# A change to a kernel

A Trainium2 kernel in Tile for eight cores. Each change is traced through the code before it is run; then its result is given, and at the end why.

## The inputs

From the reference program:

~~~python
kernel_name = 'mk_xattn_ffn_d1_seqx_r8_37946d'
~~~

The reference program's inputs, by name, type and shape, before any split over the cores:

~~~text
x: bfloat16 [32, 64, 128]
ctx_1024: bfloat16 [32, 64, 128]
L0_xattn_Wq: bfloat16 [128, 128]
L0_xattn_bq: bfloat16 [128]
L0_xattn_Wk: bfloat16 [128, 128]
L0_xattn_bk: bfloat16 [128]
L0_xattn_Wv: bfloat16 [128, 128]
L0_xattn_bv: bfloat16 [128]
L0_xattn_Wo: bfloat16 [128, 128]
L0_xattn_bo: bfloat16 [128]
L0_ffn_router_w: bfloat16 [8, 128]
L0_ffn_router_b: bfloat16 [8]
L0_ffn_w1: bfloat16 [8, 512, 128]
L0_ffn_b1: bfloat16 [8, 512]
L0_ffn_w2: bfloat16 [8, 128, 512]
L0_ffn_b2: bfloat16 [8, 128]
L0_ffn_ln_w: bfloat16 [128]
L0_ffn_ln_b: bfloat16 [128]
~~~

## The kernel

This version passes the check below.

~~~python
import math
from concourse import mybir
from concourse.bass import Dst, RemoteDMATransfer
from concourse.libnrt import (
    PhysicalAddress,
    get_dma_mask_from_physical,
    logical_to_physical_core_id,
)
BF = mybir.dt.bfloat16
F32 = mybir.dt.float32
I32 = mybir.dt.int32
U32 = mybir.dt.uint32
ALU = mybir.AluOpType
ACTF = mybir.ActivationFunctionType
AX = mybir.AxisListType
ET = mybir.EngineType
CORES = ("core_a", "core_b", "hbm")
GROUPS = [list(range(8))]
SHIFT = 1.0 / 16.0
def input_shard_spec():
    return {
        "x": (CORES, None, None),
        "ctx_1024": (CORES, None, None),
        "L0_ffn_w1": ("core_a", ("core_b", "hbm"), None),
        "L0_ffn_b1": ("core_a", ("core_b", "hbm")),
        "L0_ffn_w2": ("core_a", None, ("core_b", "hbm")),
    }
def kernel(tc, ins, outs):
    nc = tc.nc
    with (
        tc.sbuf_pool(name="const", bufs=1) as cp,
        tc.sbuf_pool(name="gp", bufs=16) as gp,
        tc.psum_pool(name="ps", bufs=1) as ps,
    ):
        every = cp.tile([128, 8, 2, 128], BF, name="every")
        wall = [cp.tile([128, 8, 2, 2, 128], BF, name=f"wall{q}") for q in range(2)]
        _body(tc, ins, outs[0], cp, gp, ps, every, wall)
def _row(ap):
    return ap.rearrange("(a d) -> a d", a=1)
ORDER = """
warm:P warm:P warm:P warm:P warm:P warm:P bn0:V warm:P warm:P cwm:G ag0:V ctxT:P:pc@0 idf:V pw0:G wkT:P:pwk@1
cenc:V wqT:P:pwq@2 ctxTc:A warm:P wT0c:V warm:P evm:G wT1c:A warm:P xh0:V pk00:P:pk00@0 bn1:V pk01:P:pk01@1
px0:P:px0@2 k400:A pk11:P:pk11@3 ag1:V pk10:P:pk10@4 k402:V xT0:A w1T:P:pw1@5 pw1:G k412:A k401:V k403:A
k410:V q0:P:pq0@2 ctxDg:G k413:A wvT:P:pwv@0 xh1:V w2T:P:pw2@6 qT0:A k411:V w1Tc:A px1:P:px1@3 ent:G wvc:V
sc00:P:s00@2 sc01:P:s01@4 sc03:P:s03@1 xT1:V b1m:P:pw1c@0 wsh1:A rd03:V q1:P:pq1@3 cen:P rd00:V sc02:P:s02@5
qT1:A wsh0:A rd01:V mm03:P mm00:P sc12:P:s12@3 rd02:V vbm0:G sc11:P:s11@6 ex03:A mm01:P sh0:G ex00:A rd11:V
va0:P:pv0@0 mm02:P ex01:A rd12:V sc10:P:s10@1 vbm1:G sc13:P:s13@2 ex02:A pt00:P:ppt00@4 rd10:V vo0:A
pt01:P:ppt01@5 rd13:V po00:A mm11:P mm10:P po01:V mm12:P mm13:P ex11:A av00:P:u0@4 ex10:A av01:P rw:P:prw@5
ex12:A va1:P:pv1@6 rc0:V ex13:A woT:P:pwo@1 an0:V pt10:P:ppt10@0 vo1:A woc:V at0:P:pa0@4 pt11:P:ppt11@2 po10:A
atc0:V xi0:P:x10@6 warm:P po11:V wo0:P av10:P:u1@0 bs0:V av11:P xi1:P:x11@2 ba0:V rc1:V warm:P bp0:A warm:P
xc0:V warm:P warm:P warm:P an1:V gtab:A dg0:V h20:V at1:P:pa1@0 ph0:P:ph0@4 atc1:V hs0:V pz0:P:pz0@1 wo1:P
up00:P:hh00@4 bs1:V rwc:A hT0:A xb0:V up01:P:hh01@7 ba1:V ge00:A pl0:P:pl0@1 up04:P:hh04@6 bp1:G lg0:V
up02:P:hh02@5 ge01:A mx0:V up03:P:hh03@4 dd0:V ix0:V ge02:A h21:V up06:P:hh06@1 xf0:G dn00:P:py00@7 eh0:V
ge03:A ph1:P:ph1@0 xb1:V up05:P:hh05@5 em0:G hs1:V dn01:P:py01@3 th0:A ge04:A hT1:V dn02:P:py02@4 cw0:V
pl1:P:pl1@0 ge05:A cq0:G up07:P:hh07@2 mi00:V up10:P:hh10@6 lg1:V ge06:A mx1:V cT0:P:ct0@7 mi01:V
up12:P:hh12@5 dd1:G ix1:V dn03:P:py03@0 ge07:A cc0:V xf1:G mi02:V up11:P:hh11@1 eh1:G th1:A b20:P:b20@7 ge10:A
dn04:P:py04@3 mi03:V dn05:P:py05@2 ge11:A em1:G dn06:P:py06@4 ba20:V dn10:P:py10@6 cw1:V ge12:A mi04:V
up13:P:hh13@7 cq1:G mi10:V dn11:P:py11@1 ge13:A mi05:V cT1:P:ct1@3 dn12:P:py12@5 mi11:V dn07:P:py07@6 cc1:A
mi06:V up14:P:hh14@2 mi12:V b21:P:b21@3 up15:P:hh15@1 mi07:V ge14:A dn13:P:py13@4 ba21:V up16:P:hh16@5 cb0:V
ge15:A mi13:V dn14:P:py14@2 ca0:V up17:P:hh17@3 ge16:A mi14:V cp0:G dn15:P:py15@1 t10:V ge17:A dn16:P:py16@5
mi15:V ob0:V dn17:P:py17@3 mi16:V sd0:G mi17:V cb1:V ca1:V t11:V cp1:G ob1:V sd1:G
"""
def _tok(ap):
    return ap.rearrange("b s d -> (b s) d").rearrange("(c p) d -> p c d", p=128)
def _tok2(ap):
    return ap.rearrange("b s d -> (b s) d").rearrange("(c i j) d -> c j i d", c=2, j=2)
def _body(tc, ins, out, cp, gp, ps, every, wall):
    nc = tc.nc
    V, S, G, T, SP = nc.vector, nc.scalar, nc.gpsimd, nc.tensor, nc.sync
    def sb(name, shape, dt=F32):
        return cp.tile([128, *shape], dt, name=name)
    xt = sb("xt", [2, 128], BF)
    ctxt = sb("ctxt", [2, 128], BF)
    wn = sb("wn", [4, 128], BF)
    w1n = sb("w1n", [4, 128], BF)
    w2n = sb("w2n", [4, 128], BF)
    rows = sb("rows", [3, 128], BF)
    b1r = sb("b1r", [512], BF)
    rwn = cp.tile([8, 128], BF, name="rwn")
    rbb = sb("rbb", [8], BF)
    b2z = sb("b2z", [128], BF)
    lnw = sb("lnw", [128], BF)
    lnb = sb("lnb", [128], BF)
    iot = sb("iot", [128], I32)
    pid4 = sb("pid4", [4], I32)
    j4 = sb("j4", [4], I32)
    i8 = sb("i8", [8], I32)
    i8f = sb("i8f", [8])
    mh = sb("mh", [1])
    sel = sb("sel", [128], BF)
    selb1 = sb("selb1", [128], BF)
    idb = sb("idb", [128], BF)
    idf = sb("idf", [128])
    cen = sb("cen", [128], BF)
    msk = sb("msk", [4])
    st = sb("st", [2, 9])
    mv = sb("mv", [2, 2])
    rs = sb("rs", [2])
    xh = sb("xh", [2, 128], BF)
    lnv = sb("lnv", [2])
    sv = sb("sv", [2, 4, 4, 64], BF)
    vbd = [sb(f"vbd{c}", [2, 8, 18], BF) for c in range(2)]
    att = sb("att", [2, 128], BF)
    rden = sb("rden", [2, 16])
    cwp = sb("cwp", [2, 8])
    cwb = sb("cwb", [2, 128], BF)
    ctxD = sb("ctxD", [4, 2, 64], BF)
    ctxT = sb("ctxT", [256], BF)
    wT = sb("wT", [4, 128], BF)
    w1T = sb("w1T", [512], BF)
    k4 = sb("k4", [4, 256], BF)
    xT = sb("xT", [2, 128], BF)
    qT = sb("qT", [2, 128], BF)
    wsh = sb("wsh", [2, 2, 2, 128], BF)
    negm = sb("negm", [2, 4, 4], BF)
    p = sb("p", [2, 4, 256], BF)
    pT = sb("pT", [2, 8, 128], BF)
    attT = sb("attT", [2, 128], BF)
    rwT = sb("rwT", [8])
    st2 = sb("st2", [2, 9])
    mv2 = sb("mv2", [2, 2])
    rs2 = sb("rs2", [2])
    h2 = sb("h2", [2, 128])
    hT = sb("hT", [2, 128])
    xc = sb("xc", [128], BF)
    dg = sb("dg", [128], BF)
    hs = sb("hs", [2, 128], BF)
    lg = sb("lg", [2, 8])
    mx = sb("mx", [2, 8])
    ix = sb("ix", [2, 8], U32)
    ixf = sb("ixf", [2, 2])
    dd = sb("dd", [2])
    th = sb("th", [2])
    eh = sb("eh", [2, 2, 8])
    em = sb("em", [2, 8])
    es = sb("es", [2, 8])
    cwT = sb("cwT", [2, 128], BF)
    x1b = sb("x1b", [2, 128])
    acc = sb("acc", [2, 128])
    st3 = sb("st3", [2, 9])
    mv3 = sb("mv3", [2, 2])
    rs3 = sb("rs3", [2])
    t1 = sb("t1", [2, 128])
    ob = sb("ob", [2, 128], BF)
    def head():
        S.preload_act_table_set("natural_log_exp_and_others")
        SP.dma_start(out=xt[:, 0, :], in_=_tok2(ins["x"][:])[0])
        SP.dma_start(out=ctxt[:], in_=ins["ctx_1024"][:].rearrange("b s d -> (b s) d").rearrange("(p c) d -> p c d", c=2))
        G.dma_start(wn[:, 0, :], ins["L0_xattn_Wk"][:])
        SP.dma_start(out=wn[:, 1, :], in_=ins["L0_xattn_Wq"][:])
        SP.dma_start(out=xt[:, 1, :], in_=_tok2(ins["x"][:])[1])
        SP.dma_start(out=w1n[:], in_=ins["L0_ffn_w1"][:].rearrange("e f h -> (e f) h").rearrange("(p j) h -> p j h", j=4))
        SP.dma_start(out=w2n[:], in_=ins["L0_ffn_w2"][:].rearrange("e h f -> (e h) f").rearrange("(p j) f -> p j f", j=4))
        SP.dma_start(out=wn[:, 2, :], in_=ins["L0_xattn_Wv"][:])
        SP.dma_start(out=wn[:, 3, :], in_=ins["L0_xattn_Wo"][:])
        G.iota(iot[:], pattern=[[1, 128]], base=0, channel_multiplier=-1)
        G.iota(pid4[:], pattern=[[0, 4]], base=0, channel_multiplier=1)
        G.iota(j4[:], pattern=[[1, 4]], base=0, channel_multiplier=0)
        G.iota(i8[:], pattern=[[1, 8]], base=0, channel_multiplier=0)
        V.memset(rows[:].rearrange("p k d -> p (k d)").bitcast(F32), 0.0)
        V.memset(b1r[:].bitcast(F32), 0.0)
        V.memset(mh[:], -0.5)
        for stat, eps in ((st, 1e-5), (st2, 1e-5), (st3, 1e-12)):
            G.memset(stat[:, :, 6:8], 0.0)
            G.memset(stat[:, :, 8:9], 128 * eps)
        V.memset(sel[:].bitcast(F32), 0.0)
        V.memset(sel[0:1, :], 1.0)
        V.memset(selb1[:].bitcast(F32), 0.0)
        V.memset(selb1[0:1, :], 1.0 / (128.0 * SHIFT))
        V.tensor_scalar(idb[:], iot[:], 0.0, None, ALU.is_equal)
        V.tensor_scalar(pid4[:], pid4[:], 3, 3, ALU.logical_shift_right, ALU.bitwise_and)
        V.tensor_tensor(msk[:], pid4[:], j4[:], ALU.is_equal)
        G.dma_start(rows[0:1, 0, :], _row(ins["L0_xattn_bq"][:]))
        G.dma_start(b1r[0:1, :].rearrange("a (e f) -> a e f", e=4), ins["L0_ffn_b1"][:].rearrange("(a e) f -> a e f", a=1))
        V.tensor_copy(i8f[:], i8[:])
        V.memset(b2z[:].bitcast(F32), 0.0)
        SP.dma_start(out=rows[0:1, 1, :], in_=_row(ins["L0_xattn_bv"][:]))
        SP.dma_start(out=rows[0:1, 2, :], in_=_row(ins["L0_xattn_bo"][:]))
        SP.dma_start(out=rwn[:], in_=ins["L0_ffn_router_w"][:])
        SP.dma_start(out=rbb[:], in_=_row(ins["L0_ffn_router_b"][:]).to_broadcast([128, 8]))
        SP.dma_start(out=b2z[0:8, :], in_=ins["L0_ffn_b2"][:])
        SP.dma_start(out=lnw[:], in_=_row(ins["L0_ffn_ln_w"][:]).to_broadcast([128, 128]))
        SP.dma_start(out=lnb[:], in_=_row(ins["L0_ffn_ln_b"][:]).to_broadcast([128, 128]))
    shapes = {
        "pc": ([2, 128], BF), "pwk": ([128], BF), "pk": ([128], F32), "pwq": ([128], BF), "px": ([128], BF),
        "pq": ([128], F32), "s": ([4, 64], F32), "pw1": ([4, 128], BF), "pw1c": ([512], F32), "pw2": ([4, 128], BF),
        "pwv": ([128], BF), "pwo": ([128], BF), "pv": ([2, 128], F32), "ppt": ([4, 128], BF), "u": ([16, 9], F32), "pa": ([128], BF),
        "x1": ([128], F32), "ph": ([128], F32), "pz": ([128], F32), "prw": ([8], BF), "pl": ([8], F32), "ct": ([128], BF),
        "b2": ([128], F32), "hh": ([4, 128], F32), "py": ([128], F32), "wu": ([128], F32),
    }
    B = {}
    gg = {}
    def alloc(name, bank):
        shape, dt = shapes[name] if name in shapes else shapes[name.rstrip("0123456789")] if name[:2] not in ("x1", "b2") else shapes[name[:2]]
        B[name] = ps.tile([128, *shape], dt, name=name, tag=f"b{bank}")
    def copy(eng, out, src):
        S.copy(out, src) if eng is S else V.tensor_copy(out, src)
    steps = {}
    def step(name):
        def put(f):
            steps[name] = f
        return put
    def transposes(tile, srcs, ident):
        for i, src in enumerate(srcs):
            T.transpose(tile[:, i, :], src, ident)
    def interleaved(ap):
        return ap.rearrange("p j q -> p q j")
    def warm(e):
        T.matmul(B["wu"][:], idb[:], idb[:], start=True, stop=True, skip_group_check=True)
    steps["warm"] = warm
    def power(c, out, src):
        def f(e):
            if e is G:
                G.tensor_tensor(out[:, c : c + 1], src[:, c, 1:2], mh[:], ALU.pow)
            else:
                S.activation(lnv[:, c : c + 1], src[:, c, 1:2], ACTF.Ln)
                S.activation(out[:, c : c + 1], lnv[:, c : c + 1], ACTF.Exp, scale=-0.5)
        return f
    steps["ctxT"] = lambda e: transposes(B["pc"], [ctxt[:, c, :] for c in range(2)], idb[:])
    steps["ctxTc"] = lambda e: copy(e, ctxT[:].rearrange("p (q j) -> p q j", j=2), interleaved(B["pc"][:]))
    steps["wkT"] = lambda e: T.transpose(B["pwk"][:], wn[:, 0, :], idb[:])
    steps["wT0c"] = lambda e: copy(e, wT[:, 0, :], B["pwk"][:])
    steps["wqT"] = lambda e: T.transpose(B["pwq"][:], wn[:, 1, :], idb[:])
    steps["wT1c"] = lambda e: copy(e, wT[:, 1, :], B["pwq"][:])
    steps["idf"] = lambda e: V.tensor_scalar(idf[:], iot[:], 0.0, None, ALU.is_equal)
    steps["cenc"] = lambda e: V.tensor_scalar(cen[:], idf[:], -1.0 / 128.0, None, ALU.add)
    def project_keys(c, k):
        T.matmul(B[f"pk{c}{k}"][:], wT[:, 0, :], ctxT[:, 128 * c : 128 * c + 128], start=True, stop=True)
    def keys(e, c, j):
        dst, src, sc = k4[:, j, 128 * c : 128 * c + 128], B[f"pk{c}{j // 2}"][:], msk[:, j : j + 1]
        if e is S:
            S.activation(dst, src, ACTF.Copy, scale=sc)
        else:
            V.tensor_scalar(dst, src, sc, None, ALU.mult)
    for c in range(2):
        for k in range(2):
            steps[f"pk{c}{k}"] = lambda e, c=c, k=k: project_keys(c, k)
        for j in range(4):
            steps[f"k4{c}{j}"] = lambda e, c=c, j=j: keys(e, c, j)
    steps["w1T"] = lambda e: transposes(B["pw1"], [w1n[:, j, :] for j in range(4)], idb[:])
    steps["w1Tc"] = lambda e: copy(e, w1T[:].rearrange("p (q j) -> p q j", j=4), interleaved(B["pw1"][:]))
    steps["b1m"] = lambda e: T.matmul(B["pw1c"][:], selb1[:], b1r[:], start=True, stop=False)
    steps["cen"] = lambda e: T.matmul(B["pw1c"][:], cen[:], w1T[:], start=False, stop=True)
    steps["wsh0"] = lambda e: copy(e, wsh[:, :, 0], B["pw1c"][:].rearrange("p (q i f) -> p q i f", q=2, i=2))
    steps["w2T"] = lambda e: transposes(B["pw2"], [w2n[:, j, :] for j in range(4)], idb[:])
    steps["wsh1"] = lambda e: copy_w2(e)
    steps["wvT"] = lambda e: T.transpose(B["pwv"][:], wn[:, 2, :], idb[:])
    steps["wvc"] = lambda e: copy(e, wT[:, 2, :], B["pwv"][:])
    steps["woT"] = lambda e: T.transpose(B["pwo"][:], wn[:, 3, :], idb[:])
    steps["woc"] = lambda e: copy(e, wT[:, 3, :], B["pwo"][:])
    def copy_w2(e):
        src = B["pw2"][:].rearrange("p j (q i f) -> p q i f j", q=2, i=2)
        for q in range(2):
            copy(e, wsh[:, q, 1].rearrange("p i (f j) -> p i f j", j=4), src[:, q])
    steps["rw"] = lambda e: T.transpose(B["prw"][:], rwn[:], idb[0:8, 0:8])
    steps["rwc"] = lambda e: copy(e, rwT[:], B["prw"][:])
    steps["ctxDg"] = lambda e: G.tensor_copy(
        ctxD[:], ctxT[:].rearrange("p (b t) -> p b t", b=4).unsqueeze(2).to_broadcast([128, 4, 2, 64])
    )
    steps["evm"] = lambda e: G.memset(every[:].rearrange("p r j d -> p (r j d)").bitcast(F32), 0.0)
    steps["cwm"] = lambda e: G.memset(cwb[:].rearrange("p c d -> p (c d)").bitcast(F32), 0.0)
    steps["gtab"] = lambda e: S.preload_act_table(ACTF.Gelu)
    def vzero(c):
        G.memset(vbd[c][:].rearrange("p b r d -> p (b r d)").bitcast(F32), 0.0)
        G.memset(vbd[c][0:64, :, :, 8:9], 1.0)
        G.memset(vbd[c][64:128, :, :, 17:18], 1.0)
    def query(c):
        T.matmul(B[f"pq{c}"][:], wT[:, 1, :], xT[:, c, :], start=True, stop=False)
        T.matmul(B[f"pq{c}"][:], rows[:, 0, :], sel[:], start=False, stop=True)
    def scores(c, g):
        for q0 in range(0, 128, 32):
            t0 = c * 128 + (q0 // 32 % 2) * 64
            T.matmul(
                B[f"s{c}{g}"][q0 : q0 + 32],
                qT[32 * g : 32 * g + 32, c, q0 : q0 + 32],
                k4[32 * g : 32 * g + 32, :, t0 : t0 + 64],
                start=True,
                stop=True,
                skip_group_check=True,
            )
    def maxima(e, c, g):
        src = B[f"s{c}{g}"] if e is V else sv[:, c, g]
        e.tensor_reduce(negm[:, c, g, :], src[:] if e is V else src, AX.X, ALU.max, negate=True)
    def shift(c, g):
        T.matmul(
            B[f"s{c}{g}"][:],
            idb[:],
            negm[:, c, g, :].unsqueeze(2).to_broadcast([128, 4, 64]),
            start=False,
            stop=True,
            skip_group_check=True,
        )
    def expo(c, g):
        S.activation(p[:, c, g, :], B[f"s{c}{g}"][:].rearrange("p j k -> p (j k)"), ACTF.Exp, scale=1.0 / math.sqrt(8.0))
    def values(c):
        pv = B[f"pv{c}"]
        for b in range(2):
            T.matmul(pv[:, b, :], ctxD[:, 2 * c + b, :, :].rearrange("p r t -> p (r t)"), wT[:, 2, :], start=True, stop=False)
            T.matmul(pv[:, b, :], sel[:], rows[:, 1, :], start=False, stop=True)
    def values_out(e, c):
        for j2 in range(2):
            src = B[f"pv{c}"][64 * j2 : 64 * j2 + 64].rearrange("p b (r j d) -> p (b r) j d", j=2, d=8)[:, :, j2, :]
            copy(e, vbd[c][64 * j2 : 64 * j2 + 64].rearrange("p b r d -> p (b r) d")[:, :, 9 * j2 : 9 * j2 + 8], src)
    def ptrans(c, h):
        transposes(B[f"ppt{c}{h}"], [p[:, c, r // 2, 128 * (r % 2) : 128 * (r % 2) + 128] for r in range(4 * h, 4 * h + 4)], idb[:])
    def av(c, h):
        u = B[f"u{c}"]
        for r in range(4 * h, 4 * h + 4):
            for q0 in range(0, 128, 32):
                T.matmul(u[q0 : q0 + 32, 2 * r : 2 * r + 2, :], pT[:, c, r, q0 : q0 + 32], vbd[c][:, q0 // 32 % 2, r, :], start=True, stop=True)
    def x1_init(c):
        T.matmul(B[f"x1{c}"][:], idb[:], xt[:, c, :], start=True, stop=False)
        T.matmul(B[f"x1{c}"][:], sel[:], rows[:, 2, :], start=False, stop=False)
    order = [(q, e, a) for q in range(2) for e in range(2 * q, 2 * q + 2) for a in range(2)]
    def up(c, n):
        q, e, a = order[n]
        for k in range(4):
            T.matmul(B[f"hh{c}{n}"][:, k, :], wall[q][:, 4 * a + k, 0, e - 2 * q, :], hs[:, c, :], start=True, stop=True)
    def gelu(c, n):
        gg[c, n] = gp.tile([128, 4, 128], BF, name="gg")
        S.activation(gg[c, n][:], B[f"hh{c}{n}"][:], ACTF.Gelu)
    def down(c, n):
        q, e, a = order[n]
        for k in range(4):
            T.matmul(B[f"py{c}{n}"][:], gg[c, n][:, k, :], wall[q][:, 4 * a + k, 1, e - 2 * q, :], start=(k == 0), stop=(k == 3))
    def mix(c, n):
        q, e, a = order[n]
        ex = 4 * a + e
        base = h2 if n == 0 else acc
        V.scalar_tensor_tensor(acc[:, c, :], B[f"py{c}{n}"][:], cwp[:, c, ex : ex + 1], base[:, c, :], ALU.mult, ALU.add)
    def one_hot(e, c):
        for k in range(2):
            e.tensor_scalar(eh[:, c, k, :], i8f[:], ixf[:, c, k : k + 1], 0.5, ALU.is_equal, ALU.mult)
    def half_sums(e, c):
        e.tensor_tensor(em[:, c, :], eh[:, c, 0, :], eh[:, c, 1, :], ALU.subtract)
        e.tensor_tensor(es[:, c, :], eh[:, c, 0, :], eh[:, c, 1, :], ALU.add)
    def attention_steps(c):
        s = steps
        s[f"bn{c}"] = lambda e: V.bn_stats(st[:, c, 0:6], xt[:, c, :])
        s[f"ag{c}"] = lambda e: V.bn_aggr(mv[:, c, :], st[:, c, :])
        s[f"pw{c}"] = power(c, rs, mv)
        s[f"xh{c}"] = lambda e: V.tensor_scalar(xh[:, c, :], xt[:, c, :], mv[:, c, 0:1], rs[:, c : c + 1], ALU.subtract, ALU.mult)
        s[f"px{c}"] = lambda e: T.transpose(B[f"px{c}"][:], xh[:, c, :], idb[:])
        s[f"xT{c}"] = lambda e: copy(e, xT[:, c, :], B[f"px{c}"][:])
        s[f"q{c}"] = lambda e: query(c)
        s[f"qT{c}"] = lambda e: copy(e, qT[:, c, :], B[f"pq{c}"][:])
        for g in range(4):
            s[f"sc{c}{g}"] = lambda e, g=g: scores(c, g)
            s[f"rd{c}{g}"] = lambda e, g=g: maxima(e, c, g)
            s[f"sv{c}{g}"] = lambda e, g=g: copy(e, sv[:, c, g], B[f"s{c}{g}"][:])
            s[f"mm{c}{g}"] = lambda e, g=g: shift(c, g)
            s[f"ex{c}{g}"] = lambda e, g=g: expo(c, g)
        s[f"vbm{c}"] = lambda e: vzero(c)
        s[f"va{c}"] = lambda e: values(c)
        s[f"vo{c}"] = lambda e: values_out(e, c)
        for h in range(2):
            s[f"pt{c}{h}"] = lambda e, h=h: ptrans(c, h)
            s[f"po{c}{h}"] = lambda e, h=h: copy(e, pT[:, c, 4 * h : 4 * h + 4, :], B[f"ppt{c}{h}"][:])
            s[f"av{c}{h}"] = lambda e, h=h: av(c, h)
        s[f"rc{c}"] = lambda e: V.reciprocal(rden[:, c, :], B[f"u{c}"][:, :, 8])
        s[f"an{c}"] = lambda e: V.tensor_tensor(
            att[:, c, :].rearrange("p (h d) -> p h d", h=16),
            B[f"u{c}"][:, :, 0:8],
            rden[:, c, :].unsqueeze(2).to_broadcast([128, 16, 8]),
            ALU.mult,
        )
        s[f"at{c}"] = lambda e: T.transpose(B[f"pa{c}"][:], att[:, c, :], idb[:])
        s[f"atc{c}"] = lambda e: copy(e, attT[:, c, :], B[f"pa{c}"][:])
        s[f"xi{c}"] = lambda e: x1_init(c)
        s[f"wo{c}"] = lambda e: T.matmul(B[f"x1{c}"][:], attT[:, c, :], wT[:, 3, :], start=False, stop=True)
    def ffn_steps(c, cc):
        s = steps
        s[f"bs{c}"] = lambda e: V.bn_stats(st2[:, c, 0:6], B[f"x1{c}"][:])
        s[f"ba{c}"] = lambda e: V.bn_aggr(mv2[:, c, :], st2[:, c, :])
        s[f"bp{c}"] = power(c, rs2, mv2)
        s[f"h2{c}"] = lambda e: V.tensor_scalar(h2[:, c, :], B[f"x1{c}"][:], mv2[:, c, 0:1], rs2[:, c : c + 1], ALU.subtract, ALU.mult)
        s[f"xb{c}"] = lambda e: V.tensor_tensor(x1b[:, c, :], B[f"x1{c}"][:], lnb[:], ALU.add)
        if c == 0:
            s[f"xc{c}"] = lambda e: V.tensor_scalar(xc[:], B[f"x1{c}"][:], mv2[:, c, 0:1], None, ALU.subtract)
            s[f"dg{c}"] = lambda e: V.tensor_scalar(dg[:], idb[:], rs2[:, c : c + 1], None, ALU.mult)
            s[f"ph{c}"] = lambda e: T.matmul(B[f"ph{c}"][:], xc[:], dg[:], start=True, stop=True)
            tz = f"pz{c}"
        else:
            tz = f"ph{c}"
        s[tz] = lambda e: T.transpose(B[tz][:], h2[:, c, :], idf[:])
        s[f"hs{c}"] = lambda e: V.tensor_scalar(hs[:, c, :], B[f"ph{c}"][:], SHIFT, None, ALU.add)
        s[f"hT{c}"] = lambda e: copy(e, hT[:, c, :], B[tz][:])
        s[f"pl{c}"] = lambda e: T.matmul(B[f"pl{c}"][:], hT[:, c, :], rwT[:], start=True, stop=True)
        s[f"lg{c}"] = lambda e: V.tensor_tensor(lg[:, c, :], B[f"pl{c}"][:], rbb[:], ALU.add)
        s[f"mx{c}"] = lambda e: V.max(mx[:, c, :], lg[:, c, :])
        s[f"dd{c}"] = lambda e: e.tensor_tensor(dd[:, c : c + 1], mx[:, c, 0:1], mx[:, c, 1:2], ALU.subtract)
        s[f"th{c}"] = lambda e: S.activation(th[:, c : c + 1], dd[:, c : c + 1], ACTF.Tanh, scale=0.5)
        s[f"ix{c}"] = lambda e: V.max_index(ix[:, c, :], mx[:, c, :], lg[:, c, :])
        s[f"xf{c}"] = lambda e: e.tensor_copy(ixf[:, c, :], ix[:, c, 0:2])
        s[f"eh{c}"] = lambda e: one_hot(e, c)
        s[f"em{c}"] = lambda e: half_sums(e, c)
        s[f"cw{c}"] = lambda e: V.scalar_tensor_tensor(cwp[:, c, :], em[:, c, :], th[:, c : c + 1], es[:, c, :], ALU.mult, ALU.add)
        s[f"cq{c}"] = lambda e: G.tensor_copy(cwb[:, c, 0:8], cwp[:, c, :])
        s[f"cT{c}"] = lambda e: T.transpose(B[f"ct{c}"][:], cwb[:, c, :], idb[:])
        s[f"cc{c}"] = lambda e: copy(e, cwT[:, c, :], B[f"ct{c}"][:])
        s[f"b2{c}"] = lambda e: T.matmul(B[f"b2{c}"][:], cwT[:, c, :], b2z[:], start=True, stop=True)
        s[f"ba2{c}"] = lambda e: V.tensor_tensor(acc[:, c, :], B[f"b2{c}"][:], acc[:, c, :], ALU.add)
        for n in range(8):
            s[f"up{c}{n}"] = lambda e, n=n: up(c, n)
            s[f"ge{c}{n}"] = lambda e, n=n: gelu(c, n)
            s[f"dn{c}{n}"] = lambda e, n=n: down(c, n)
            s[f"mi{c}{n}"] = lambda e, n=n: mix(c, n)
        s[f"cb{c}"] = lambda e: V.bn_stats(st3[:, c, 0:6], acc[:, c, :])
        s[f"ca{c}"] = lambda e: V.bn_aggr(mv3[:, c, :], st3[:, c, :])
        s[f"cp{c}"] = power(c, rs3, mv3)
        s[f"t1{c}"] = lambda e: V.scalar_tensor_tensor(t1[:, c, :], acc[:, c, :], mv3[:, c, 0:1], lnw[:], ALU.subtract, ALU.mult)
        s[f"ob{c}"] = lambda e: V.scalar_tensor_tensor(ob[:, c, :], t1[:, c, :], rs3[:, c : c + 1], x1b[:, c, :], ALU.mult, ALU.add)
        s[f"sd{c}"] = lambda e: send(cc, c)
        s[f"st{c}"] = lambda e: store(c)
    def send(cc, c):
        for arm in tc.SwitchCoreId([ET.Pool]):
            rank = arm.logical % 8
            dst = logical_to_physical_core_id(arm.logical - rank, arm.node_id_4, trn_type="TRN2")
            pa = PhysicalAddress.from_phys(dst, node_id=arm.node_id_4)
            mask = get_dma_mask_from_physical(int(arm) % 128, dst)
            engines = [e for e in range(16) if mask >> e & 1][:8]
            cc.remote_dma_fused(
                [
                    RemoteDMATransfer(
                        dma_engine_mask=sum(1 << e for e in engines[4 * j : 4 * j + 4]),
                        src=ob[64 * j : 64 * j + 64, c, :],
                        dst=Dst(every[64 * c : 64 * c + 64, rank, j, :], rid=pa.rid, pnc=pa.pnc, write_sem=cc.sems[2 + c].sem),
                    )
                    for j in range(2)
                ]
            )
            if rank == 0:
                cc.wait_inc(cc.sems[2 + c], 64, acquire=[every[64 * c : 64 * c + 64]])
    def store(c):
        o = out[:].rearrange("b s d -> (b s) d").rearrange("(r c i j) d -> c i r (j d)", r=8, c=2, j=2)
        SP.dma_start(out=o[c], in_=every[64 * c : 64 * c + 64].rearrange("i r j d -> i r (j d)"))
    for c in range(2):
        attention_steps(c)
    engines = {"P": T, "A": S, "V": V, "G": G}
    def run(items):
        for item in items:
            name, eng, *tiles = item.split(":")
            for t in tiles:
                alloc(*t.split("@"))
            steps[name](engines[eng])
    items = ORDER.split()
    at = items.index("ent:G")
    with tc.manual_schedule():
        head()
        alloc("wu", 7)
        run(items[:at])
        with tc.collective(replica_groups=GROUPS, shared_outs=[every[:], wall[0][:], wall[1][:]], sems=4) as cc:
            def share(q):
                cc.remote_dma_broadcast_einops(
                    wall[q][:].rearrange("p r w i f -> p r (w i f)"),
                    wsh[:, q].rearrange("p w i f -> p (w i f)"),
                    remote_sem=cc.sems[q],
                    repeat="R p f -> S p R f",
                )
            for c in range(2):
                ffn_steps(c, cc)
            def share_all(e):
                share(0)
                share(1)
                for q in range(2):
                    cc.wait_inc(cc.sems[q], 16, acquire=[wall[q][:]])
            steps["sh0"] = share_all
            run(items[at + 1 :])
        store(0)
        store(1)
~~~

## The check

Each version is built for the chip and then run in the instruction-level simulator with its race detector on. The run must end, and the outputs must be finite and agree with the reference within bounds. A version can fail by a data race, a semaphore race, a deadlock, NaN or inf, wrong values, a read of memory that it has not written, or a refusal by the build. The simulator fills memory that was never written with NaN and refuses most reads of bytes that still belong to an earlier tile. Tile gives a tile its slot at its first write; tiles of one tag take their slots in the order in which the code first writes them, while other ready work may be reordered; a deadlock over slots is found when the kernel is built. The race detector takes semaphore waits and drains, with what follows from them, as order. Queue order serves between TensorE's matmuls and transposes, except in the row-tile case below; on another engine it does not order a compute instruction's write after an earlier compute instruction's read, whatever the distance. It also counts as data races, when nothing orders them, two engines on one PSUM bank and 32-partition quadrant, reads included; two matmuls from different row tiles of one tiling mode into one bank and quadrant; and two Pool instructions in which different Q7 cores both read or both write the same 16 partitions, the cores being counted from each operand's start partition. A wait on an engine's compute instruction covers its earlier compute instructions. Most reads of SBUF or PSUM bytes last written under another tensor's name are refused, padding included.

## Change 1, to the kernel above

~~~diff
--- before.py
+++ after.py
@@ -38,32 +38,30 @@
 def _row(ap):
     return ap.rearrange("(a d) -> a d", a=1)
 ORDER = """
-warm:P warm:P warm:P warm:P warm:P warm:P bn0:V warm:P warm:P cwm:G ag0:V ctxT:P:pc@0 idf:V pw0:G wkT:P:pwk@1
-cenc:V wqT:P:pwq@2 ctxTc:A warm:P wT0c:V warm:P evm:G wT1c:A warm:P xh0:V pk00:P:pk00@0 bn1:V pk01:P:pk01@1
-px0:P:px0@2 k400:A pk11:P:pk11@3 ag1:V pk10:P:pk10@4 k402:V xT0:A w1T:P:pw1@5 pw1:G k412:A k401:V k403:A
-k410:V q0:P:pq0@2 ctxDg:G k413:A wvT:P:pwv@0 xh1:V w2T:P:pw2@6 qT0:A k411:V w1Tc:A px1:P:px1@3 ent:G wvc:V
-sc00:P:s00@2 sc01:P:s01@4 sc03:P:s03@1 xT1:V b1m:P:pw1c@0 wsh1:A rd03:V q1:P:pq1@3 cen:P rd00:V sc02:P:s02@5
-qT1:A wsh0:A rd01:V mm03:P mm00:P sc12:P:s12@3 rd02:V vbm0:G sc11:P:s11@6 ex03:A mm01:P sh0:G ex00:A rd11:V
-va0:P:pv0@0 mm02:P ex01:A rd12:V sc10:P:s10@1 vbm1:G sc13:P:s13@2 ex02:A pt00:P:ppt00@4 rd10:V vo0:A
-pt01:P:ppt01@5 rd13:V po00:A mm11:P mm10:P po01:V mm12:P mm13:P ex11:A av00:P:u0@4 ex10:A av01:P rw:P:prw@5
-ex12:A va1:P:pv1@6 rc0:V ex13:A woT:P:pwo@1 an0:V pt10:P:ppt10@0 vo1:A woc:V at0:P:pa0@4 pt11:P:ppt11@2 po10:A
-atc0:V xi0:P:x10@6 warm:P po11:V wo0:P av10:P:u1@0 bs0:V av11:P xi1:P:x11@2 ba0:V rc1:V warm:P bp0:A warm:P
-xc0:V warm:P warm:P warm:P an1:V gtab:A dg0:V h20:V at1:P:pa1@0 ph0:P:ph0@4 atc1:V hs0:V pz0:P:pz0@1 wo1:P
-up00:P:hh00@4 bs1:V rwc:A hT0:A xb0:V up01:P:hh01@7 ba1:V ge00:A pl0:P:pl0@1 up04:P:hh04@6 bp1:G lg0:V
-up02:P:hh02@5 ge01:A mx0:V up03:P:hh03@4 dd0:V ix0:V ge02:A h21:V up06:P:hh06@1 xf0:G dn00:P:py00@7 eh0:V
-ge03:A ph1:P:ph1@0 xb1:V up05:P:hh05@5 em0:G hs1:V dn01:P:py01@3 th0:A ge04:A hT1:V dn02:P:py02@4 cw0:V
-pl1:P:pl1@0 ge05:A cq0:G up07:P:hh07@2 mi00:V up10:P:hh10@6 lg1:V ge06:A mx1:V cT0:P:ct0@7 mi01:V
-up12:P:hh12@5 dd1:G ix1:V dn03:P:py03@0 ge07:A cc0:V xf1:G mi02:V up11:P:hh11@1 eh1:G th1:A b20:P:b20@7 ge10:A
-dn04:P:py04@3 mi03:V dn05:P:py05@2 ge11:A em1:G dn06:P:py06@4 ba20:V dn10:P:py10@6 cw1:V ge12:A mi04:V
-up13:P:hh13@7 cq1:G mi10:V dn11:P:py11@1 ge13:A mi05:V cT1:P:ct1@3 dn12:P:py12@5 mi11:V dn07:P:py07@6 cc1:A
-mi06:V up14:P:hh14@2 mi12:V b21:P:b21@3 up15:P:hh15@1 mi07:V ge14:A dn13:P:py13@4 ba21:V up16:P:hh16@5 cb0:V
-ge15:A mi13:V dn14:P:py14@2 ca0:V up17:P:hh17@3 ge16:A mi14:V cp0:G dn15:P:py15@1 t10:V ge17:A dn16:P:py16@5
-mi15:V ob0:V dn17:P:py17@3 mi16:V sd0:G mi17:V cb1:V ca1:V t11:V cp1:G ob1:V sd1:G
+warm:P warm:P warm:P warm:P bn0:V warm:P warm:P ag0:V cwm:G ctxT:P:pc@0 idf:V warm:P pw0:G cenc:V wkT:P:pwk@1
+ctxTc:A wqT:P:pwq@2 warm:P wT0c:V evm:G warm:P xh0:V wT1c:A pk00:P:pk00@1 bn1:V pk01:P:pk01@0 px0:P:px0@2
+k400:A pk11:P:pk11@3 ag1:V pk10:P:pk10@4 k402:V w1T:P:pw1@5 xT0:A pw1:G k412:A k401:V k403:A q0:P:pq0@2 k410:V
+ctxDg:G wvT:P:pwv@6 k413:A xh1:V w2T:P:pw2@1 qT0:A k411:V w1Tc:A ent:G px1:P:px1@3 wvc:V sc00:P:s00@2
+sc01:P:s01@4 sc03:P:s03@0 xT1:V b1m:P:pw1c@6 wsh1:A rd03:V q1:P:pq1@3 cen:P rd00:V sc02:P:s02@5 qT1:A wsh0:A
+rd01:V mm03:P mm00:P vbm0:G sc12:P:s12@3 rd02:V sc11:P:s11@1 ex03:A mm01:P sh0:G ex00:A rd11:V va0:P:pv0@6
+mm02:P ex01:A rd12:V sc10:P:s10@0 vbm1:G sc13:P:s13@2 ex02:A pt00:P:ppt00@4 rd10:V vo0:A pt01:P:ppt01@5 rd13:V
+po00:A mm11:P mm10:P po01:V mm12:P mm13:P ex11:A av00:P:u0@4 ex10:A av01:P rw:P:prw@5 ex12:A va1:P:pv1@1 rc0:V
+ex13:A woT:P:pwo@0 an0:V pt10:P:ppt10@6 vo1:A woc:V at0:P:pa0@4 pt11:P:ppt11@2 po10:A atc0:V xi0:P:x10@1
+warm:P po11:V wo0:P av10:P:u1@6 bs0:V av11:P xi1:P:x11@2 ba0:V rc1:V warm:P bp0:A warm:P xc0:V warm:P warm:P
+warm:P warm:P an1:V warm:P gtab:A warm:P warm:P dg0:V warm:P h20:V at1:P:pa1@6 ph0:P:ph0@4 warm:P atc1:V
+warm:P hs0:V pz0:P:pz0@0 wo1:P warm:P up00:P:hh00@4 bs1:V rwc:A hT0:A xb0:V up01:P:hh01@7 ba1:V ge00:A
+pl0:P:pl0@0 up04:P:hh04@1 bp1:G lg0:V up02:P:hh02@5 ge01:A mx0:V up03:P:hh03@4 dd0:V ix0:V ge02:A h21:V
+up06:P:hh06@0 xf0:G dn00:P:py00@7 eh0:V ge03:A ph1:P:ph1@6 xb1:V up05:P:hh05@5 em0:G hs1:V dn01:P:py01@3 th0:A
+ge04:A hT1:V dn02:P:py02@4 cw0:V pl1:P:pl1@6 ge05:A cq0:G up07:P:hh07@2 mi00:V up10:P:hh10@1 lg1:V ge06:A
+mx1:V cT0:P:ct0@7 mi01:V up12:P:hh12@5 dd1:G ix1:V dn03:P:py03@6 ge07:A cc0:V xf1:G mi02:V up11:P:hh11@0 eh1:G
+th1:A b20:P:b20@7 ge10:A dn04:P:py04@3 mi03:V dn05:P:py05@2 ge11:A em1:G dn06:P:py06@4 ba20:V dn10:P:py10@1
+cw1:V ge12:A mi04:V up13:P:hh13@7 cq1:G mi10:V dn11:P:py11@0 ge13:A mi05:V cT1:P:ct1@3 dn12:P:py12@5 mi11:V
+dn07:P:py07@1 cc1:A mi06:V up14:P:hh14@2 mi12:V b21:P:b21@3 up15:P:hh15@0 mi07:V ge14:A dn13:P:py13@4 ba21:V
+up16:P:hh16@5 cb0:V ge15:A mi13:V dn14:P:py14@2 ca0:V up17:P:hh17@3 ge16:A mi14:V cp0:G dn15:P:py15@0 t10:V
+ge17:A dn16:P:py16@5 mi15:V ob0:V dn17:P:py17@3 mi16:V sd0:G mi17:V cb1:V ca1:V t11:V cp1:G ob1:V sd1:G
 """
 def _tok(ap):
     return ap.rearrange("b s d -> (b s) d").rearrange("(c p) d -> p c d", p=128)
-def _tok2(ap):
-    return ap.rearrange("b s d -> (b s) d").rearrange("(c i j) d -> c j i d", c=2, j=2)
 def _body(tc, ins, out, cp, gp, ps, every, wall):
     nc = tc.nc
     V, S, G, T, SP = nc.vector, nc.scalar, nc.gpsimd, nc.tensor, nc.sync
@@ -144,11 +142,11 @@
     ob = sb("ob", [2, 128], BF)
     def head():
         S.preload_act_table_set("natural_log_exp_and_others")
-        SP.dma_start(out=xt[:, 0, :], in_=_tok2(ins["x"][:])[0])
+        SP.dma_start(out=xt[:, 0, :], in_=_tok(ins["x"][:])[:, 0, :])
         SP.dma_start(out=ctxt[:], in_=ins["ctx_1024"][:].rearrange("b s d -> (b s) d").rearrange("(p c) d -> p c d", c=2))
         G.dma_start(wn[:, 0, :], ins["L0_xattn_Wk"][:])
         SP.dma_start(out=wn[:, 1, :], in_=ins["L0_xattn_Wq"][:])
-        SP.dma_start(out=xt[:, 1, :], in_=_tok2(ins["x"][:])[1])
+        SP.dma_start(out=xt[:, 1, :], in_=_tok(ins["x"][:])[:, 1, :])
         SP.dma_start(out=w1n[:], in_=ins["L0_ffn_w1"][:].rearrange("e f h -> (e f) h").rearrange("(p j) h -> p j h", j=4))
         SP.dma_start(out=w2n[:], in_=ins["L0_ffn_w2"][:].rearrange("e h f -> (e h) f").rearrange("(p j) f -> p j f", j=4))
         SP.dma_start(out=wn[:, 2, :], in_=ins["L0_xattn_Wv"][:])
@@ -264,8 +262,10 @@
         G.memset(vbd[c][:].rearrange("p b r d -> p (b r d)").bitcast(F32), 0.0)
         G.memset(vbd[c][0:64, :, :, 8:9], 1.0)
         G.memset(vbd[c][64:128, :, :, 17:18], 1.0)
+    def paired(ap):
+        return ap.rearrange("p (i j) -> p j i", j=2)
     def query(c):
-        T.matmul(B[f"pq{c}"][:], wT[:, 1, :], xT[:, c, :], start=True, stop=False)
+        T.matmul(B[f"pq{c}"][:], wT[:, 1, :], paired(xT[:, c, :]), start=True, stop=False)
         T.matmul(B[f"pq{c}"][:], rows[:, 0, :], sel[:], start=False, stop=True)
     def scores(c, g):
         for q0 in range(0, 128, 32):
@@ -309,7 +309,7 @@
             for q0 in range(0, 128, 32):
                 T.matmul(u[q0 : q0 + 32, 2 * r : 2 * r + 2, :], pT[:, c, r, q0 : q0 + 32], vbd[c][:, q0 // 32 % 2, r, :], start=True, stop=True)
     def x1_init(c):
-        T.matmul(B[f"x1{c}"][:], idb[:], xt[:, c, :], start=True, stop=False)
+        T.matmul(B[f"x1{c}"][:], paired(idb[:]), xt[:, c, :], start=True, stop=False)
         T.matmul(B[f"x1{c}"][:], sel[:], rows[:, 2, :], start=False, stop=False)
     order = [(q, e, a) for q in range(2) for e in range(2 * q, 2 * q + 2) for a in range(2)]
     def up(c, n):
~~~

### Trace

1. Hunks in the diff's order.
   - ORDER is rewritten. Many tiles move between tags b0, b1 and b6 (for example pk00 0→1, s03 1→0, u1 0→6, x10 6→1). Extra `warm:P` items appear, and some neighbours swap.
   - `_tok2` is deleted.
   - Both x loads now use `_tok(ins["x"][:])[:, c, :]`, writing xt.
   - A helper `paired` is added.
   - `query` uses `paired(xT[:, c, :])` as moving operand into pq{c}.
   - `x1_init` uses `paired(idb[:])` as stationary operand into x1{c}.

2. x load. Formerly xt partition 64j+i held token 128c+2i+j. `_tok` is "(c p) d -> p c d", so partition p now holds token 128c+p. Shape [128,128] goes into xt[:, c, :], which is [128,128]. `_tok` is still defined, and no printed line uses `_tok2` any more. Everything that reads xt must now tolerate natural order. Its readers are `bn{c}`, `xh{c}` and `x1_init`. The first two are per partition, with mv and rs in the same order, so xh is simply in natural order. mv and rs have no other readers.

3. Is the old order restored before scores? px transposes xh, so xT column t is token t. `paired` is "p (i j) -> p j i" with j=2, so flat column 64j+i reads column 2i+j. Column 0 reads 0, column 1 reads 2, column 63 reads 126, column 64 reads 1, column 127 reads 127. This is exactly the old query order. The bias matmul `rows[:, 0, :], sel[:]` gives every column the same addition. In `scores`, q0=32 uses i=32..63, so tokens 64..127 and t0=128c+64; q0=64 uses tokens 1,3,..63 and t0=128c. The batch match holds.

4. Is the residual permuted the same way? The matmul gives out[m,n]=sum_k lhsT[k,m]·xt[k,n]. With m=64j+i the stationary column is idb column 2i+j, so out[m]=xt[2i+j]. att is in query order, and wo adds onto x1 in that order. The send slices `ob[64 * j : 64 * j + 64, c, :]` and the store "(r c i j)" still match.

5. Operand legality. The moving operand is [128,2,64] with a step of 2 bf16 elements inside a partition, against pq [128,128]. Passing code already mixes ranks: `av` writes a [32,2,9] output from an 18-wide row. Element counts are 128 and 128. The stationary operand is also [128,2,64], which gives 128 columns. The Trainium skill's SBUF page lets later dims be plain element steps along the partition, and its TensorE page describes strided weight reads with a column step far beyond 2. No printed line shows a three-dimensional lhsT accepted by the builder, so some doubt remains here, though no rule forbids it.

6. Could a tag's next tile be written before the old tile's last reader is issued, and so deadlock? Each bank is followed in the new text.
   - b0: pc (ctxTc) → pk01 (k402, k403) → s03 (ex03) → s10 (ex10) → pwo (woc) → pz0 (hT0) → pl0 (lg0) → hh06 (ge06) → hh11 (ge11) → py11 (mi11) → hh15 (ge15) → py15. Each parenthesised reader stands before the next allocation.
   - b1: pwk (wT0c) → pk00 (k400, k401) → pw2 (wsh1) → s11 (ex11) → pv1 (vo1) → x10 → hh04 (ge04) → hh10 (ge10) → py10 (mi10) → py07. x10 is read by bs0, xc0, h20 and xb0; `xb0:V` precedes `up04:P:hh04@1`.
   - b6: pwv (wvc) → pw1c (wsh0) → pv0 (vo0) → ppt10 (po10) → u1 (rc1, an1) → pa1 (atc1) → ph1 (hs1, hT1) → pl1 (lg1) → py03. `hT1:V` precedes `pl1:P:pl1@6`.

7. The remaining banks.
   - b2: pwq, px0, pq0, s00, s13, ppt11, x11, hh07, py05, hh14, py14. x11 is last read by `xb1:V`, ahead of up07.
   - b3: pk11, px1, pq1, s12, py01, py04, ct1, b21, hh17, py17. k413 precedes px1; mi04 precedes cT1.
   - b4: pk10, s01, ppt00, u0, pa0, ph0, hh00, hh03, py02, py06, py13. `k411:V` precedes sc01; an0 precedes at0.
   - b5: pw1, s02, ppt01, prw, hh02, hh05, hh12, py12, hh16, py16. `rwc:A` precedes up02.
   - b7: wu, hh01, py00, ct0, b20, hh13. Does any added warm that writes wu follow `up01:P:hh01@7`? The last warm stands between wo1 and up00, so none does.

8. Data order inside ORDER, at the swapped places. `ag0:V cwm:G` and pw0 still precede xh0. pk00 follows ctxTc and wT0c. q0 follows xT0 and wT1c. All four k40x precede sc00, and k411 precedes sc12. rdcg precedes mmcg, which precedes excg, for all eight; at `rd13:V po00:A mm11:P mm10:P`, rd10 is earlier. pt00 needs ex00 and ex01, both earlier; pt01 needs ex02, and ex03 is far earlier. vbm0 precedes vo0, and vbm1 precedes vo1. wsh0 and wsh1 precede sh0. ctxDg still precedes ent, as does evm, so the zeroing of `every` is ahead of the collective. `ent:G` is present for `items.index`. No ffn step appears before it.

9. Open accumulations. x10 on b1 runs from xi0 to wo0 with only a warm on b7 between. x11 on b2 runs from xi1 to wo1 with av11, warms, at1 on b6, ph0 on b4 and pz0 on b0 between. pw1c on b6 has only q1 on b3 between. Each score bank goes from its start=True matmuls to `shift` with start=False; s03 on b0, s11 on b1 and s10 on b0 have no foreign matmul in their bank between. The PSUM page says a first_mm clears only its own bank and quadrants, so no partial sum is lost.

10. Do different row tiles meet in one bank? The four g values in flight for c=0 sit in b2, b4, b5 and b0; for c=1 they sit in b3, b1, b0 and b2. s10 (g=0) follows s03 (g=3) on b0, but ex03 reads the finished s03 first, and the new tile's write has to wait on that read. s13 (g=3) follows s00 on b2 behind ex00 in the same way. These pairs are ordered by waits, beyond queue order.

11. Pool and collective. The Pool sequence cwm, pw0, evm, pw1, ctxDg, ent, vbm0, sh0, vbm1 is unchanged in relative order. Semaphores and counts in send, share and wait_inc are untouched. gp still has 16 gg tiles for bufs=16.

12. Weighing. The token permutation moves from the DMA to two operand views and comes out identical, and every bank hand-over has its last reader issued first. The riskiest new access is `paired(idb[:])` as stationary; its column 64j+i selects token 2i+j, which closes it on values, with only builder acceptance of the rank left as doubt. The forecast is a pass; a build refusal would be the next candidate.

Verdict before the run: it passes the check (chance of passing: 87 in 100).

### Result

The version was refused by the build.

~~~text
AssertionError: matmul: the stationary operand (lhsT) lowers to [[128, 128], [1, 2], [2, 64]], which must be a [K, M] pattern with exactly one free dimension (got 3 dims including the partition dim); slice or rearrange lhsT so its free dims merge (the compiler back end: "RHS AP can only have one free dimension")
~~~

## Trying a fix

The builder refuses the stationary operand of a matmul: lhsT lowers to [[128, 128], [1, 2], [2, 64]], two free dims where exactly one is allowed. Change 1 rewrote the first matmul of `x1_init` to take `paired(idb[:])`. A partition step of 128 is the row of `idb`. "p (i j) -> p j i" with j=2 gives j step 1, count 2, and i step 2, count 64. These do not merge, since the outer step would have to be 2 * 64 = 128. Step 5 left this open. In `query` the view of `xT` is the moving operand, outside this rule, and q0 is issued before xi0. A repair can supply the same column order, 2i+j at 64j+i, in contiguous form. One VectorE copy in `head` does so once for both c and keeps the full-width accumulation, whereas two half matmuls would split its start.

~~~diff
--- before.py
+++ after.py
@@ -89,4 +89,5 @@
     selb1 = sb("selb1", [128], BF)
     idb = sb("idb", [128], BF)
+    idp = sb("idp", [128], BF)
     idf = sb("idf", [128])
     cen = sb("cen", [128], BF)
@@ -173,4 +174,5 @@
         V.tensor_copy(i8f[:], i8[:])
         V.memset(b2z[:].bitcast(F32), 0.0)
+        V.tensor_copy(idp[:].rearrange("p (j i) -> p j i", j=2), paired(idb[:]))
         SP.dma_start(out=rows[0:1, 1, :], in_=_row(ins["L0_xattn_bv"][:]))
         SP.dma_start(out=rows[0:1, 2, :], in_=_row(ins["L0_xattn_bo"][:]))
@@ -310,5 +312,5 @@
                 T.matmul(u[q0 : q0 + 32, 2 * r : 2 * r + 2, :], pT[:, c, r, q0 : q0 + 32], vbd[c][:, q0 // 32 % 2, r, :], start=True, stop=True)
     def x1_init(c):
-        T.matmul(B[f"x1{c}"][:], paired(idb[:]), xt[:, c, :], start=True, stop=False)
+        T.matmul(B[f"x1{c}"][:], idp[:], xt[:, c, :], start=True, stop=False)
         T.matmul(B[f"x1{c}"][:], sel[:], rows[:, 2, :], start=False, stop=False)
     order = [(q, e, a) for q in range(2) for e in range(2 * q, 2 * q + 2) for a in range(2)]
~~~

`idp[:]` has one free dim of 128 columns, and its column 64j+i equals column 2i+j of `idb`, so the residual keeps the intended order. `paired` is defined before `head()` is called. The copy follows the write of `idb` on VectorE, and Tile supplies its waits and that of the matmul. The tile adds 256 bytes per partition and touches no PSUM bank. What remains is a later fault that the build refusal hid, for instance in the new bank order; a pass is likely. Chance of passing: 90 in 100.

The patched version passed the check.

The pass confirms that `idp[:]` is accepted as lhsT, and that the bank moves, the natural-order x loads and the `query` view hold together in the check; it was not run on a chip. The patch cures the fault for the check and keeps the rest of change 1. It gives up one tile and one VectorE instruction, queued ahead of `bn0:V`; an `ORDER` item later than that and before `xi0:P:x10@1` could hold the copy instead.

## Why change 1 failed

The deciding rule comes from the message: outside `perf_mode=DoubleRow`, the builder takes a stationary operand only if it lowers to a [K, M] pattern with exactly one free dimension. Before the change the permutation sat in the x load through `_tok2`, so `x1_init` could hand over plain `idb[:]`. In the patched version it sits in a `tensor_copy`, whose operands may take the extra dims, and the view left in `query` builds as a moving operand.

On a chip. The build refuses this version, so no program exists and nothing reaches a chip.

The trace in hindsight. Step 5 went wrong. It reached the very operand, wrote that "No printed line shows a three-dimensional lhsT accepted by the builder", and closed with "no rule forbids it". Its supports do not settle how many free dims lhsT may have. That the chip can apply later element steps along a partition does not make the builder accept them for the weights, and a column step is one step between columns, whereas this pattern needs two dims. The rank of the output in `av` says nothing about the weights.

A hint was printed: the other stationary operands, such as `wT[:, 0, :]`, `qT[32 * g : 32 * g + 32, c, q0 : q0 + 32]` and, in `up`, `wall[q][:, 4 * a + k, 0, e - 2 * q, :]`, have one free dim, and `values` flattens `ctxD` with "p r t -> p (r t)" before using it as lhsT. Step 12 named the operand the riskiest and a build refusal as the next candidate, yet kept the pass.

Steps 3 and 4 hold on the values. Three slips did no harm: step 3 gives q0=32 "tokens 64..127", though its columns are only the even tokens 64 to 126; step 9 puts av11 between xi1 and wo1, though `ORDER` has `av11:P xi1:P:x11@2`, and step 2 says that mv and rs have no other readers, though `power` reads mv too.

To carry over. When a change moves a permutation from a DMA into a matmul operand view, write out the view's [step, count] list for lhsT: its free dims must merge into one, while a moving operand may keep two.
